# A change to a kernel

A Trainium2 kernel in Tile for eight cores. Each change is traced through the code before it is run; then its result is given, and at the end why.

## The inputs

From the reference program:

~~~python
kernel_name = 'mk_prb_d1_jaxref_r2_a3d7d2'
~~~

The reference program's inputs, by name, type and shape, before any split over the cores:

~~~text
L0_attn_x: bfloat16 [4, 2048, 512]
L0_attn_g: bfloat16 [512]
L0_attn_Wqkv: bfloat16 [512, 1536]
L0_attn_Wo: bfloat16 [512, 512]
L0_ffn_wg: bfloat16 [512, 128]
L0_ffn_we: bfloat16 [128, 512, 512]
~~~

## The kernel

This version passes the check below.

~~~python
import ml_dtypes
import numpy as np
import concourse.bass as bass
import concourse.tile as tile
from concourse import mybir
from concourse.libnrt import ArmIdentity, get_dma_mask_from_physical
F32 = mybir.dt.float32
BF = mybir.dt.bfloat16
F16 = mybir.dt.float16
I32 = mybir.dt.int32
U32 = mybir.dt.uint32
ALU = mybir.AluOpType
ACTF = mybir.ActivationFunctionType
AX = mybir.AxisListType
GROUPS = [list(range(8))]
SCALE = 1.0 / (32.0 ** 0.5)
SHIFT = 20.0
RC = 224
def input_shard_spec():
    return {"L0_ffn_we": (("core_a", "core_b", "hbm"), None, None)}
def _consts():
    i = np.arange(128)
    h = np.zeros((128, 6, 128), np.float16)
    h[:, 0] = i[None, :]
    h[:, 1] = np.eye(128)
    h[:, 2] = i[None, :] > i[:, None]
    h[:, 3] = (i[None, :] > i[:, None]) & (i[None, :] // 8 == i[:, None] // 8)
    h[:, 4] = 1
    h[:, 5] = i[None, :] <= i[:, None]
    ir = np.zeros((16, 8, 32), np.float16)
    for r in range(8):
        ir[:, r, :16] = 1024 * r * np.eye(16)
        ir[:, r, 16:] = RC * r * np.eye(16)
    b = np.concatenate([np.eye(128), np.ones((128, 128))], 1).astype(ml_dtypes.bfloat16)
    tok = (i[:, None] + 128 * np.arange(8)[None, :]).astype(np.float32)
    m = np.repeat((i[None, :] < i[:, None]).astype(np.int8)[:, None, :], 4, 1)
    return h, ir, b, tok, m
def kernel(tc, ins, outs):
    nc = tc.nc
    xf = ins["L0_attn_x"].rearrange("b s d -> (b s) d")
    out = outs[0].rearrange("b s d -> (b s) d")
    g_d, wqkv_d, wo_d = ins["L0_attn_g"], ins["L0_attn_Wqkv"], ins["L0_attn_Wo"]
    wg_d, we_d = ins["L0_ffn_wg"], ins["L0_ffn_we"]
    pid = nc.partition_id()
    with tc.sbuf_pool(name="per", bufs=1) as per, \
         tc.sbuf_pool(name="wk", bufs=3) as wk, \
         tc.tile_pool(name="dr", bufs=1, space=bass.MemoryType.DRAM) as dr, \
         tc.psum_pool(name="psS", bufs=2) as psS, \
         tc.psum_pool(name="psT", bufs=1) as psT, \
         tc.psum_pool(name="psM", bufs=2) as psM, \
         tc.psum_pool(name="psO", bufs=1) as psO:
        def P(shape, dt, name):
            return per.tile(shape, dt, name=name, tag=name)
        wep_cm = tc.sbuf_pool(name="wep", bufs=6)
        wep = wep_cm.__enter__()
        wyb_cm = tc.sbuf_pool(name="wyb", bufs=1)
        wyb = wyb_cm.__enter__()
        ea_cm = tc.sbuf_pool(name="ea", bufs=1)
        ea = ea_cm.__enter__()
        def E(shape, dt, name):
            return ea.tile(shape, dt, name=name, tag=name)
        x9 = P([128, 9, 512], BF, "x9")
        warm = E([1, 1], F32, "warm")
        nc.vector.memset(warm[:], 0.0)
        nc.scalar.activation(out=warm[:], in_=warm[:], func=ACTF.Exp)
        wg = E([128, 4, 129], BF, "wg")
        nc.scalar.dma_start(out=wg[:, :, 0:128], in_=wg_d[:, :].rearrange("(c p) e -> p c e", p=128))
        h_np, ir_np, b_np, tok_np, m_np = _consts()
        cb = P([128, 256], BF, "cb")
        nc.scalar.dma_start(out=cb[:], in_=nc.inline_tensor(b_np, name="const_b")[:, :])
        pidu = P([128, 1], U32, "pidu")
        nc.gpsimd.dma_start(out=pidu[:], in_=nc.partition_id_tensor[:, :].to_broadcast([128, 1]))
        ch = P([128, 6, 128], F16, "ch")
        nc.gpsimd.dma_start(out=ch[:], in_=nc.inline_tensor(h_np, name="const_h")[:, :, :])
        tokL = P([128, 8], F32, "tokL")
        nc.gpsimd.dma_start(out=tokL[:], in_=nc.inline_tensor(tok_np, name="const_tok")[:, :])
        IR = E([16, 8, 32], F16, "IR")
        nc.gpsimd.dma_start(out=IR[:], in_=nc.inline_tensor(ir_np, name="const_ir")[:, :, :])
        msk = P([128, 4, 128], mybir.dt.int8, "msk")
        nc.gpsimd.dma_start(out=msk[:], in_=nc.inline_tensor(m_np, name="const_m")[:, :, :])
        for a, b in ((1, 3), (3, 5), (5, 7), (7, 9)):
            n = (b - a) * 128
            nc.sync.dma_start(
                out=x9[:, a:b, :],
                in_=xf[bass.ds(pid * 1024 + (a - 1) * 128, n), :].rearrange("(t p) d -> p t d", p=128))
        last = nc.sync.dma_start(out=x9[:, 0, :], in_=xf[bass.ds(((pid * 8 + 63) % 64) * 128, 128), :])
        gb = P([128, 4], BF, "gb")
        wqr = E([128, 4, 1536], BF, "wqr")
        wo = P([128, 4, 512], BF, "wo")
        with tc.issue_after(last.ins):
            with nc.allow_non_contiguous_dma(reason="512 gains, once"):
                nc.sync.dma_start(out=gb[:], in_=g_d[:].rearrange("(c p) -> p c", p=128))
            nc.sync.dma_start(out=wqr[:], in_=wqkv_d[:, :].rearrange("(c p) e -> p c e", p=128))
            lastw = nc.sync.dma_start(out=wo[:], in_=wo_d[:, :].rearrange("(c p) e -> p c e", p=128))
        zero = E([128, 512], BF, "zero")
        nc.vector.memset(zero[:], 0.0)
        SBs = [dr.tile([8 * RC, 512], BF, name=f"SB{h}") for h in range(2)]
        wes = []
        with tc.issue_after(lastw.ins):
            def we_load(e):
                we = wep.tile([128, 4, 512], BF, name="we", tag="we")
                with tc.issue_after(lastw.ins):
                    nc.sync.dma_start(out=we[:], in_=we_d[e, :, :].rearrange("(c p) f -> p c f", p=128))
                return we
            for e in range(16):
                wes.append(we_load(e) if e < 6 else (lambda e=e: we_load(e)))
            zfs = [nc.sync.dma_start(out=S[:].rearrange("(p k) d -> p k d", p=128), in_=zero[:].unsqueeze(1).to_broadcast([128, RC // 16, 512]))
                   for S in SBs]
        idb, onesb = cb[:, 0:128], cb[:, 128:256]
        iota, idh, up, bd, ones, lo = (ch[:, k, :] for k in range(6))
        nc.vector.memset(wg[:, :, 128:129], -1.0 / 512.0)
        csum = E([128, 128], F32, "csum")
        pcs = psM.tile([128, 128], F32, name="pcs", tag="mm")
        for c in range(4):
            nc.tensor.matmul(pcs[:], lhsT=onesb, rhs=wg[:, c, 0:128], start=c == 0, stop=c == 3)
        nc.vector.tensor_copy(out=csum[:], in_=pcs[:])
        lg = E([128, 8, 128], F32, "lg")
        mx = E([128, 8, 8], F32, "mx")
        ix = P([128, 8, 8], U32, "ix")
        ixf = P([128, 8, 2], F32, "ixf")
        M = E([128, 8, 2, 128], F16, "M")
        MT = E([128, 8, 2, 128], F16, "MT")
        MV = E([128, 8, 2, 2, 128], F16, "MV")
        negm = P([128, 9], F32, "negm")
        rl = P([128, 8, 2], F32, "rl")
        pcn = psO.tile([1, 256], F32, name="pcn", tag="o")
        xts, pgs = [None] * 8, [None] * 2
        def tr(t):
            pt = psS.tile([128, 4, 128], BF, name="ptx", tag="s", padded_shape=[128, 16, 128])
            for c in range(4):
                nc.tensor.transpose(pt[:, c, :], x9[:, t + 1, c * 128:(c + 1) * 128], idb)
            xts[t] = wk.tile([128, 4, 128], BF, name="xt", tag="xt")
            nc.scalar.copy(out=xts[t][:], in_=pt[:])
        def top(a):
            lps = []
            for t in (a, a + 1):
                lp = psM.tile([128, 129], F32, name="lp", tag="mm")
                for c in range(4):
                    nc.tensor.matmul(lp[:], lhsT=xts[t][:, c, :], rhs=wg[:, c, :], start=c == 0, stop=c == 3)
                lps.append(lp)
            for t in (a, a + 1):
                nc.vector.scalar_tensor_tensor(out=lg[:, t, :], in0=csum[:], scalar=lps[t - a][:, 128:129], in1=lps[t - a][:, 0:128],
                                               op0=ALU.mult, op1=ALU.add)
                nc.vector.tensor_copy(out=negm[:, t + 1:t + 2], in_=lps[t - a][:, 128:129])
            for t in (a, a + 1):
                nc.vector.max(out=mx[:, t, :], in_=lg[:, t, :])
            for t in (a, a + 1):
                nc.vector.max_index(out=ix[:, t, :], in_max=mx[:, t, :], in_values=lg[:, t, :])
            nc.vector.tensor_copy(out=ixf[:, a:a + 2, :], in_=ix[:, a:a + 2, 0:2])
            for t in (a, a + 1):
                for c in range(2):
                    m = nc.vector.tensor_scalar(out=M[:, t, c, :], in0=iota, scalar1=ixf[:, t, c:c + 1], scalar2=None, op0=ALU.is_equal)
                    nc.gpsimd.tensor_scalar(out=MV[:, t, c, 0, :], in0=M[:, t, c, :], scalar1=tokL[:, t:t + 1], scalar2=None, op0=ALU.mult)
            return m
        def count(t):
            nc.tensor.matmul(pcn[:], lhsT=ones[:, 0:1], rhs=M[:, t].rearrange("p c e -> p (c e)"), start=t == 0, stop=t == 7)
        def rank(t):
            pr = psT.tile([128, 256], F32, name="pr", tag="tr")
            for j in range(t + 1):
                nc.tensor.matmul(pr[:], lhsT=up if j == t else ones, rhs=M[:, j].rearrange("p c e -> p (c e)"), start=j == 0, stop=j == t)
            for c in range(2):
                junk = wk.tile([128, 128], F16, name="junk", tag="junk")
                nc.vector.scalar_tensor_tensor(out=junk[:], in0=pr[:, c * 128:(c + 1) * 128], scalar=1.0, in1=M[:, t, c, :],
                                               op0=ALU.mult, op1=ALU.mult, accum_out=rl[:, t, c:c + 1])
        pmts = []
        def mtr(q):
            pm = psS.tile([128, 4, 128], F16, name="pmt", tag="s", padded_shape=[128, 16, 128])
            for k in range(4 * q, 4 * q + 4):
                nc.tensor.transpose(pm[:, k - 4 * q, :], M[:, k // 2, k % 2, :], idh)
            nc.scalar.copy(out=MT[:, 2 * q:2 * q + 2].rearrange("p t c e -> p (t c) e"), in_=pm[:])
        cnt = E([1, 258], F16, "cnt")
        nc.vector.memset(cnt[:, 256:258], 0.0)
        cnta = E([1, 8, 258], F16, "cnta")
        tot = E([1, 16], F32, "tot")
        wlt = E([1, 8, 4], F16, "wlt")
        pidf = P([128, 1], F32, "pidf")
        nc.vector.tensor_copy(out=pidf[:], in_=pidu[:])
        nc.vector.memset(wlt[:], 0.0)
        nc.vector.tensor_scalar(out=wlt[:, :, 0], in0=iota[0:1, 0:8], scalar1=pidf[0:1, :], scalar2=None, op0=ALU.is_lt)
        nc.vector.tensor_scalar(out=wlt[:, :, 3], in0=iota[0:1, 0:8], scalar1=pidf[0:1, :], scalar2=None, op0=ALU.is_lt)
        nc.vector.memset(wlt[:, :, 1], 1.0)
        nco = E([128, 3, 2], F16, "nco")
        nc.vector.memset(nco[:, 2, 0:1], 0.0)
        offs = E([128, 2], F16, "offs")
        pos = P([128, 16], F32, "pos")
        rlv = rl[:].rearrange("p t c -> p (t c)")
        with tc.manual_schedule(engines={mybir.EngineType.PE, mybir.EngineType.DVE}):
            tr(0)
            tr(1)
            for p in range(4):
                if p < 3:
                    tr(2 * p + 2)
                if p:
                    rank(2 * p - 2)
                if p < 3:
                    tr(2 * p + 3)
                lastm = top(2 * p)
                if p:
                    rank(2 * p - 1)
                    count(2 * p - 2)
                    count(2 * p - 1)
                if p > 1:
                    mtr(p - 2)
            count(6)
            count(7)
            lasta = nc.scalar.copy(out=cnt[:, 0:256], in_=pcn[:])
            nc.vector.tensor_reduce(out=tot[:], in_=pcn[:].rearrange("p (k o e) -> p o k e", k=2, o=16), axis=AX.XY, op=ALU.add)
            nc.vector.tensor_reduce(out=cnt[:, 256:257], in_=tot[:], axis=AX.X, op=ALU.max)
            pnc = psM.tile([128, 2], F32, name="pnc", tag="mm")
            for c in range(2):
                for t in range(8):
                    nc.tensor.matmul(pnc[:, c:c + 1], lhsT=M[:, t, c, :], rhs=ones[:, 0:1], start=t == 0, stop=t == 7)
            rank(6)
            mtr(2)
            nc.vector.tensor_copy(out=nco[:, 0, :], in_=pnc[:, 0:1].to_broadcast([128, 2]))
            nc.vector.tensor_copy(out=nco[:, 1, :], in_=pnc[:, 1:2].to_broadcast([128, 2]))
            nc.vector.tensor_copy(out=nco[:, 2, 1:2], in_=pnc[:, 0:1])
            rank(7)
            mtr(3)
            pof = psO.tile([128, 2], F32, name="pof", tag="o")
            nc.tensor.matmul(pof[:], lhsT=bd, rhs=nco[:, 0, :], start=True, stop=False)
            nc.tensor.matmul(pof[:], lhsT=bd, rhs=nco[:, 1, :], start=False, stop=False)
            nc.tensor.matmul(pof[:], lhsT=idh, rhs=nco[:, 2, :], start=False, stop=True)
            nc.vector.tensor_copy(out=offs[:], in_=pof[:])
            plo = psO.tile([128, 16], F32, name="plo", tag="o")
            for k in range(16):
                nc.tensor.matmul(plo[:, k:k + 1], lhsT=MT[:, k // 2, k % 2, :], rhs=offs[:, k % 2:k % 2 + 1], start=True, stop=True)
            nc.vector.scalar_tensor_tensor(out=pos[:], in0=plo[:], scalar=1.0, in1=rlv, op0=ALU.add, op1=ALU.add)
            far = E([128, 16], F32, "far")
            nc.vector.tensor_scalar(out=far[:], in0=pos[:], scalar1=float(RC), scalar2=16384.0, op0=ALU.is_gt, op1=ALU.mult)
            nc.vector.tensor_tensor(out=pos[:], in0=pos[:], in1=far[:], op=ALU.add)
            for k in range(0, 16, 2):
                nc.vector.tensor_scalar(out=MV[:, k // 2, 0, 1, :], in0=M[:, k // 2, 0, :], scalar1=pos[:, k:k + 1], scalar2=None, op0=ALU.mult)
                nc.scalar.activation(out=MV[:, k // 2, 1, 1, :], in_=M[:, k // 2, 1, :], func=ACTF.Copy, scale=pos[:, k + 1:k + 2])
        with tc.collective(replica_groups=GROUPS, shared_outs=[cnta[:]], sems=1) as cc:
            (rs,) = cc.sems
            inc = cc.remote_dma_broadcast_einops(cnta[:], cnt[:], remote_sem=rs, repeat="R p f -> S p R f")
            cc.wait_inc(rs, inc, acquire=[cnta[:]])
        pba = psO.tile([128, 2], F32, name="pba", tag="o")
        for r in range(8):
            nc.tensor.matmul(pba[:], lhsT=cnta[0:1, r, 0:128], rhs=wlt[0:1, r, 0:2], start=r == 0, stop=False)
        for r in range(8):
            nc.tensor.matmul(pba[:], lhsT=cnta[0:1, r, 128:256], rhs=wlt[0:1, r, 2:4], start=False, stop=r == 7)
        basec = E([128, 2], F16, "basec")
        nc.vector.tensor_copy(out=basec[:], in_=pba[:])
        plc = psO.tile([128, 16], F32, name="plc", tag="o")
        for k in range(16):
            nc.tensor.matmul(plc[:, k:k + 1], lhsT=MT[:, k // 2, k % 2, :], rhs=basec[:, k % 2:k % 2 + 1], start=True, stop=True)
        loc = P([128, 16], F32, "loc")
        nc.vector.tensor_tensor(out=loc[:], in0=plc[:], in1=rlv, op=ALU.add)
        pTa = psT.tile([128, 128], F32, name="pTa", tag="tr")
        pTb = psO.tile([128, 128], F32, name="pTb", tag="o")
        for k in range(16):
            oh = wk.tile([128, 128], F16, name="oh", tag="oh")
            nc.vector.tensor_scalar(out=oh[:], in0=iota, scalar1=loc[:, k:k + 1], scalar2=None, op0=ALU.is_equal)
            nc.tensor.matmul(pTa[:], lhsT=MV[:, k // 2, k % 2, 0, :], rhs=oh[:], start=k == 0, stop=k == 15)
            nc.tensor.matmul(pTb[:], lhsT=MV[:, k // 2, k % 2, 1, :], rhs=oh[:], start=k == 0, stop=k == 15)
        tb = E([128, 2, 128], F16, "tb")
        nc.scalar.copy(out=tb[:, 0, :], in_=pTa[:])
        nc.vector.tensor_copy(out=tb[:, 1, :], in_=pTb[:])
        tbr = E([16, 8, 256], F16, "tbr")
        with tc.collective(replica_groups=GROUPS, shared_outs=[tbr[:]], sems=1) as cc:
            (rs,) = cc.sems
            inc = cc.remote_dma_broadcast_einops(tbr[:], tb[:].rearrange("p a s -> p (a s)"), remote_sem=rs,
                                                 rearrange="R (S p) f -> S p R f")
            cc.wait_inc(rs, inc, acquire=[tbr[:]])
        occ = E([16, 8, 128], F16, "occ")
        nc.vector.tensor_scalar(out=occ[:], in0=tbr[:, :, 128:256], scalar1=0.0, scalar2=None, op0=ALU.is_gt)
        pix = psO.tile([128, 32], F32, name="pix", tag="o")
        for r in range(8):
            nc.tensor.matmul(pix[:], lhsT=occ[:, r, :], rhs=IR[:, r, :], start=r == 0, stop=False)
            nc.tensor.matmul(pix[:, 0:16], lhsT=tbr[:, r, 0:128], rhs=idh[0:16, 0:16], start=False, stop=False)
            nc.tensor.matmul(pix[:, 16:32], lhsT=tbr[:, r, 128:256], rhs=idh[0:16, 0:16], start=False, stop=r == 7)
        idx = P([128, 16], I32, "idx")
        nc.vector.tensor_copy(out=idx[:], in_=pix[:, 0:16])
        dix = P([128, 16], I32, "dix")
        nc.vector.tensor_scalar(out=dix[:], in0=pix[:, 16:32], scalar1=-1.0, scalar2=None, op0=ALU.add)
        tmax = E([1, 1], F32, "tmax")
        nc.vector.tensor_reduce(out=tmax[:], in_=cnta[:, :, 256:257].rearrange("p r o -> p (r o)"), axis=AX.X, op=ALU.max)
        fli = P([1, 1], I32, "fli")
        nc.vector.tensor_scalar(out=fli[:], in0=tmax[:], scalar1=float(RC), scalar2=None, op0=ALU.is_gt)
        tmh = E([1, 1], F16, "tmh")
        nc.vector.tensor_scalar(out=tmh[:], in0=tmax[:], scalar1=float(RC), scalar2=None, op0=ALU.is_gt)
        pfl = psO.tile([128, 1], F32, name="pfl", tag="o")
        nc.tensor.matmul(pfl[:], lhsT=ones[0:1, :], rhs=tmh[:], start=True, stop=True)
        flc = P([128, 1], F32, "flc")
        nc.vector.tensor_copy(out=flc[:], in_=pfl[:])
        own = P([128, 8, 2], U32, "own")
        nc.vector.tensor_scalar(out=own[:], in0=ix[:, :, 0:2], scalar1=4, scalar2=None, op0=ALU.logical_shift_right)
        half = P([128, 8, 2], U32, "half")
        nc.vector.tensor_scalar(out=half[:], in0=ix[:, :, 0:2], scalar1=3, scalar2=1, op0=ALU.logical_shift_right, op1=ALU.bitwise_and)
        rif = P([128, 16], F32, "rif")
        nc.vector.tensor_copy(out=rif[:], in_=own[:].rearrange("p t c -> p (t c)"))
        hfl = P([128, 16], F32, "hfl")
        nc.vector.tensor_copy(out=hfl[:], in_=half[:].rearrange("p t c -> p (t c)"))
        nc.vector.scalar_tensor_tensor(out=rif[:], in0=hfl[:], scalar=8.0, in1=rif[:], op0=ALU.mult, op1=ALU.add)
        nc.vector.scalar_tensor_tensor(out=rif[:], in0=rif[:], scalar=float(RC), in1=pos[:], op0=ALU.mult, op1=ALU.add)
        nc.vector.tensor_scalar(out=rif[:], in0=rif[:], scalar1=-1.0, scalar2=float(16 * RC - 1), op0=ALU.add, op1=ALU.min)
        cif = P([128, 16], F32, "cif")
        nc.vector.tensor_scalar(out=cif[:], in0=loc[:], scalar1=127.0, scalar2=float(16 * RC), op0=ALU.min, op1=ALU.add)
        nc.vector.scalar_tensor_tensor(out=cif[:], in0=ixf[:].rearrange("p t c -> p (t c)"), scalar=128.0, in1=cif[:], op0=ALU.mult, op1=ALU.add)
        nc.vector.tensor_tensor(out=cif[:], in0=cif[:], in1=rif[:], op=ALU.subtract)
        ci = P([128, 16], I32, "ci")
        nc.vector.scalar_tensor_tensor(out=ci[:], in0=cif[:], scalar=flc[:], in1=rif[:], op0=ALU.mult, op1=ALU.add)
        def rsq(o, v, eps, n):
            a = wk.tile([128, n], F32, name="rsa", tag="rsa")
            h = wk.tile([128, n], I32, name="rsh", tag="rsh")
            nc.vector.tensor_scalar(out=a[:], in0=v, scalar1=eps, scalar2=None, op0=ALU.add)
            nc.vector.tensor_scalar(out=h[:], in0=a[:].bitcast(I32), scalar1=1, scalar2=None, op0=ALU.arith_shift_right)
            nc.vector.tensor_scalar(out=o.bitcast(I32), in0=h[:], scalar1=-1.0, scalar2=float(0x5f3759df), op0=ALU.mult, op1=ALU.add)
            b = wk.tile([128, n], F32, name="rsb", tag="rsb")
            for _ in range(2):
                nc.vector.scalar_tensor_tensor(out=b[:], in0=o, scalar=-0.5, in1=o, op0=ALU.mult, op1=ALU.mult)
                nc.vector.tensor_tensor(out=b[:], in0=b[:], in1=a[:], op=ALU.mult)
                nc.vector.scalar_tensor_tensor(out=o, in0=b[:], scalar=1.5, in1=o, op0=ALU.add, op1=ALU.mult)
        mv = P([128, 9, 2], F32, "mv")
        rstd = P([128, 9], F32, "rstd")
        nmr = P([128, 9], F32, "nmr")
        ss = P([128, 9], F32, "ss")
        nms = P([128, 9], F32, "nms")
        tmp9 = P([128, 9], F32, "tmp9")
        ssq = P([128, 9], F32, "ssq")
        with tc.issue_after(lasta.ins):
            for i in range(1, 9):
                junk2 = wk.tile([128, 512], BF, name="junk2", tag="junk2", bufs=1)
                nc.scalar.activation(out=junk2[:], in_=x9[:, i, :], func=ACTF.Square, bias=negm[:, i:i + 1], accum_out=ssq[:, i:i + 1])
        with tc.issue_after(lastm.ins):
            st = wk.tile([128, 6], F32, name="st", tag="st")
            nc.vector.bn_stats(out=st[:], in_=x9[:, 0, :])
            nc.vector.bn_aggr(out=mv[:, 0, :], in_=st[:])
        va = mv[:, :, 1]
        nc.vector.tensor_scalar(out=mv[:, 1:9, 1], in0=ssq[:, 1:9], scalar1=1.0 / 512.0, scalar2=None, op0=ALU.mult)
        nc.vector.tensor_scalar(out=negm[:, 0:1], in0=mv[:, 0, 0:1], scalar1=-1.0, scalar2=None, op0=ALU.mult)
        rsq(rstd[:], va, 1e-5, 9)
        nc.vector.tensor_tensor(out=nmr[:], in0=negm[:], in1=rstd[:], op=ALU.mult)
        nc.vector.tensor_tensor(out=tmp9[:], in0=rstd[:], in1=rstd[:], op=ALU.mult)
        nc.vector.tensor_tensor(out=tmp9[:], in0=tmp9[:], in1=va, op=ALU.mult)
        rsq(ss[:], tmp9[:], 1e-6, 9)
        nc.vector.tensor_tensor(out=ss[:], in0=ss[:], in1=rstd[:], op=ALU.mult)
        nc.vector.tensor_tensor(out=nms[:], in0=negm[:], in1=ss[:], op=ALU.mult)
        gs = P([128, 4], F32, "gs")
        nc.vector.tensor_copy(out=gs[:], in_=gb[:])
        wq = P([128, 4, 1536], F16, "wq")
        for c in range(4):
            with tc.issue_after(lasta.ins):
                nc.scalar.activation(out=wq[:, c, :], in_=wqr[:, c, :], func=ACTF.Copy, scale=gs[:, c:c + 1])
        xaT = P([128, 4, 1152], F16, "xaT")
        for n, i in enumerate((1, 2, 3, 4, 5, 6, 7, 8, 0)):
            xa = wk.tile([128, 512], F16, name="xa", tag="xa")
            nc.gpsimd.tensor_scalar(out=xa[:], in0=x9[:, i, :], scalar1=ss[:, i:i + 1], scalar2=nms[:, i:i + 1],
                                    op0=ALU.mult, op1=ALU.add)
            pxa = psS.tile([128, 4, 128], F16, name="pxa", tag="s", padded_shape=[128, 16, 128])
            for c in range(4):
                nc.tensor.transpose(pxa[:, c, :], xa[:, c * 128:(c + 1) * 128], idh)
            nc.scalar.copy(out=xaT[:, :, i * 128:(i + 1) * 128], in_=pxa[:])
        nrv = P([128, 8], F32, "nrv")
        nc.vector.tensor_tensor(out=nrv[:], in0=mx[:, :, 0], in1=rstd[:, 1:9], op=ALU.mult)
        nc.vector.tensor_scalar(out=nrv[:], in0=nrv[:], scalar1=-1.0, scalar2=None, op0=ALU.mult)
        Zg = P([128, 8], F32, "Zg")
        for t in range(8):
            ej = wk.tile([128, 128], F32, name="ej", tag="ej")
            nc.scalar.activation(out=ej[:], in_=lg[:, t, :], func=ACTF.Exp, bias=nrv[:, t:t + 1], scale=rstd[:, t + 1:t + 2],
                                 accum_out=Zg[:, t:t + 1])
        p2 = P([128, 8], F32, "p2")
        nc.vector.tensor_tensor(out=p2[:], in0=mx[:, :, 1], in1=rstd[:, 1:9], op=ALU.mult)
        nc.vector.tensor_tensor(out=p2[:], in0=p2[:], in1=nrv[:], op=ALU.add)
        nc.scalar.activation(out=p2[:], in_=p2[:], func=ACTF.Exp)
        p1 = P([128, 8], F32, "p1")
        nc.vector.reciprocal(out=p1[:], in_=Zg[:])
        nc.vector.tensor_tensor(out=p2[:], in0=p2[:], in1=p1[:], op=ALU.mult)
        den = P([128, 8], F32, "den")
        nc.vector.tensor_tensor(out=den[:], in0=p1[:], in1=p2[:], op=ALU.add)
        nc.vector.tensor_scalar(out=den[:], in0=den[:], scalar1=1.1920928955078125e-07, scalar2=None, op0=ALU.max)
        nc.vector.reciprocal(out=den[:], in_=den[:])
        gw = P([128, 8, 2], F32, "gw")
        nc.vector.tensor_tensor(out=gw[:, :, 0], in0=p1[:], in1=den[:], op=ALU.mult)
        nc.vector.tensor_tensor(out=gw[:, :, 1], in0=p2[:], in1=den[:], op=ALU.mult)
        nc.vector.scalar_tensor_tensor(out=gw[:].rearrange("p t c -> p (t c)"), in0=loc[:], scalar=128.0, in1=gw[:].rearrange("p t c -> p (t c)"),
                                       op0=ALU.is_lt, op1=ALU.mult)
        ea_cm.__exit__(None, None, None)
        GB = dr.tile([16 * RC + 16384, 512], BF, name="GB")
        YB = wyb.tile([128, 16, 512], BF, name="YB", tag="YB")
        scat = []
        e0 = 0
        for n in (2, 2, 4, 4, 4):
            m2 = wk.tile([128, n, 2], F32, name="m2", tag="m2")
            r2 = wk.tile([128, n], F32, name="r2", tag="r2")
            pys = []
            for k in range(n):
                e = e0 + k
                G = wk.tile([128, 512], BF, name="G", tag="G", bufs=4)
                nc.gpsimd.indirect_dma_start(out=G[:], out_offset=None, in_=xf[:, :], in_offset=bass.IndirectOffsetOnAxis(ap=idx[:, e:e + 1], axis=0))
                st = wk.tile([128, 6], F32, name="st", tag="st")
                nc.vector.bn_stats(out=st[:], in_=G[:])
                nc.vector.bn_aggr(out=m2[:, k, :], in_=st[:])
                Xn = wk.tile([128, 512], BF, name="Xn", tag="Xn", bufs=5)
                nc.vector.tensor_scalar(out=Xn[:], in0=G[:], scalar1=m2[:, k, 0:1], scalar2=None, op0=ALU.subtract)
                pys.append(Xn)
            rsq(r2[:], m2[:, :, 1], 1e-5, n)
            for k in range(n):
                e = e0 + k
                we = wes[e]() if callable(wes[e]) else wes[e]
                pt = (psO if e % 2 else psT).tile([128, 4, 128], BF, name="pt", tag="o" if e % 2 else "tr")
                for c in range(4):
                    nc.tensor.transpose(pt[:, c, :], pys[k][:, c * 128:(c + 1) * 128], idb)
                XT = wk.tile([128, 4, 128], BF, name="XT", tag="XT")
                nc.scalar.copy(out=XT[:], in_=pt[:])
                py = psM.tile([128, 512], F32, name="py", tag="mm")
                for c in range(4):
                    nc.tensor.matmul(py[:], lhsT=XT[:, c, :], rhs=we[:, c, :], start=c == 0, stop=c == 3)
                nc.scalar.activation(out=YB[:, e, :], in_=py[:], func=ACTF.Copy, scale=r2[:, k:k + 1])
                sc = nc.gpsimd.indirect_dma_start(out=SBs[e // 8][:, :], out_offset=bass.IndirectOffsetOnAxis(ap=dix[:, e:e + 1], axis=0), in_=YB[:, e, :],
                                                  in_offset=None, bounds_check=8 * RC - 1, oob_is_err=False)
                for o in scat[e // 8 * 8:]:
                    tc.declare_no_dep(sc.ins, o.ins, reason="experts send disjoint rows")
                tc.add_manual_dep(sc.ins, zfs[e // 8].ins.name, mybir.DependencyInfo(mybir.DependencyClass.Sync, mybir.DependencyReason.DATA), reason="zero fill first")
                scat.append(sc)
            e0 += n
            if e0 in (8, 16):
                h = e0 // 8 - 1
                with tc.collective(replica_groups=GROUPS, shared_outs=[GB[:]], sems=1) as cc:
                    (rs,) = cc.sems
                    inc = cc.remote_dma_broadcast_einops(GB[8 * RC * h:8 * RC * (h + 1), :].rearrange("(n r) d -> n (r d)", r=8),
                                                         SBs[h][:].rearrange("(n r) d -> n (r d)", r=8),
                                                         remote_sem=rs, rearrange="R (S i) n -> S (R i) n", exact_deps=True)
                    for o in scat[8 * h:]:
                        tc.add_manual_dep(cc.last_trigger.ins, o.ins.name, mybir.DependencyInfo(mybir.DependencyClass.Sync, mybir.DependencyReason.DATA),
                                          reason="all rows")
                    cc.wait_inc(rs, inc, acquire=[GB[:]])
        over = nc.gpsimd.value_load(fli[0:1, 0:1])
        with tc.If(over > 0):
            with tc.collective(replica_groups=GROUPS, shared_outs=[GB[:]], sems=1) as cc:
                (rs,) = cc.sems
                YD = GB[16 * RC:16 * RC + 16384, :].rearrange("(r e p) f -> r e p f", r=8, e=16)
                inc = 0
                for q in range(4):
                    inc += cc.remote_dma_broadcast_einops(YD[:, 4 * q:4 * q + 4].rearrange("r e p f -> p r e f"), YB[:, 4 * q:4 * q + 4, :],
                                                          remote_sem=rs, repeat="R p e f -> S p R e f", exact_deps=True)
                cc.wait_inc(rs, inc, acquire=[GB[:]])
        wyb_cm.__exit__(None, None, None)
        wep_cm.__exit__(None, None, None)
        par = P([128, 1], F32, "par")
        odd = P([128, 1], U32, "odd")
        nc.vector.tensor_scalar(out=odd[:], in0=pidu[:], scalar1=1, scalar2=None, op0=ALU.bitwise_and)
        nc.vector.tensor_copy(out=par[:], in_=odd[:])
        nc.vector.tensor_scalar(out=par[:], in0=par[:], scalar1=1.0, scalar2=1e30, op0=ALU.subtract, op1=ALU.mult)
        shf = P([128, 1], F32, "shf")
        nc.vector.memset(shf[:], -SHIFT)
        qT = P([128, 4, 1024], BF, "qT")
        kT = P([128, 4, 1152], BF, "kT")
        V = P([128, 9, 16, 33], BF, "V")
        nc.gpsimd.memset(V[:, :, :, 32:33], 1.0)
        def big():
            return psS.tile([128, 512], F32, name="pq", tag="s", padded_shape=[128, 1024])
        for (lo_, hi_) in ((128, 640), (640, 1152), (0, 128)):
            n = hi_ - lo_
            for hg in range(4):
                if lo_:
                    pq = big()
                    for c in range(4):
                        nc.tensor.matmul(pq[:], lhsT=wq[:, c, hg * 128:(hg + 1) * 128], rhs=xaT[:, c, lo_:hi_], start=c == 0, stop=c == 3)
                    nc.scalar.copy(out=qT[:, hg, lo_ - 128:hi_ - 128], in_=pq[:])
                pk = big()
                for c in range(4):
                    nc.tensor.matmul(pk[:, 0:n], lhsT=wq[:, c, 512 + hg * 128:512 + (hg + 1) * 128], rhs=xaT[:, c, lo_:hi_], start=c == 0, stop=c == 3)
                nc.vector.tensor_copy(out=kT[:, hg, lo_:hi_], in_=pk[:, 0:n])
        for i in range(9):
            pv = big()
            for c in range(4):
                nc.tensor.matmul(pv[:], lhsT=xaT[:, c, i * 128:(i + 1) * 128], rhs=wq[:, c, 1024:1536], start=c == 0, stop=c == 3)
            nc.scalar.copy(out=V[:, i, :, 0:32], in_=pv[:].rearrange("p (h d) -> p h d", h=16))
        oA = P([128, 8, 16, 32], BF, "oA")
        Zall = P([128, 16, 8], F32, "Zall")
        def attention(t):
            vd = wk.tile([128, 16, 33], BF, name="vd", tag="vd")
            nc.vector.tensor_tensor(out=vd[:], in0=V[:, t], in1=V[:, t + 1], op=ALU.subtract)
            for u in range(2):
                po = psO.tile([128, 8, 33], F32, name="po", tag="o")
                for w in range(2):
                    sp = psS.tile([128, 2, 2, 2, 128], F32, name="sp", tag="s")
                    for hh in range(2):
                        hg = 2 * u + hh
                        for pc_ in range(2):
                            k0 = (t + pc_) * 128
                            for r in range(2):
                                rr = slice(64 * w + 32 * r, 64 * w + 32 * r + 32)
                                nc.tensor.matmul(sp[:, r, hh, pc_, :], lhsT=kT[rr, hg, k0:k0 + 128], rhs=qT[rr, hg, t * 128:(t + 1) * 128],
                                                 start=True, stop=True)
                    if t == 0:
                        for r in range(2):
                            nc.vector.tensor_scalar(out=sp[:, r, :, 0], in0=sp[:, r, :, 0], scalar1=par[:], scalar2=None, op0=ALU.add)
                    nc.vector.copy_predicated(out=sp[:, :, :, 1, :], mask=msk[:].rearrange("p (r h) q -> p r h q", r=2), data=sp[:, :, :, 0, :])
                    pe = wk.tile([128, 2, 2, 128], BF, name="pe", tag="pe", bufs=4)
                    nc.scalar.activation(out=pe[:], in_=sp[:, :, :, 1, :], func=ACTF.Exp, bias=shf[:], scale=SCALE)
                    pu = wk.tile([128, 2, 2, 128], BF, name="pu", tag="pu", bufs=4)
                    nc.gpsimd.affine_select(out=pu[:].rearrange("p r h q -> p (r h) q"), in_=pe[:].rearrange("p r h q -> p (r h) q"),
                                            pattern=[[0, 4], [-1, 128]], compare_op=ALU.is_gt, fill=0.0, base=0, channel_multiplier=1)
                    for hh in range(2):
                        for r in range(2):
                            h = (2 * u + hh) * 4 + 2 * w + r
                            s = hh * 4 + 2 * w + r
                            nc.tensor.matmul(po[:, s, :], lhsT=pe[:, r, hh, :], rhs=V[:, t + 1, h, :], start=True, stop=False)
                            nc.tensor.matmul(po[:, s, :], lhsT=pu[:, r, hh, :], rhs=vd[:, h, :], start=False, stop=True)
                k = 2 * t + u
                nc.vector.reciprocal(out=Zall[:, k, :], in_=po[:, :, 32])
                nc.vector.tensor_tensor(out=oA[:, t, 8 * u:8 * u + 8, :], in0=po[:, :, 0:32],
                                        in1=Zall[:, k, :].unsqueeze(2).to_broadcast([128, 8, 32]), op=ALU.mult)
        bigp_cm = tc.sbuf_pool(name="bigp", bufs=1)
        bigp = bigp_cm.__enter__()
        bigs = [bigp.tile([128, 8, 2, 512], BF, name=f"big{q}", tag=f"big{q}") for q in range(4)]
        fin = bigp.tile([128, 8, 512], BF, name="fin", tag="fin")
        phys = {ArmIdentity(k, n=128).logical: k for k in range(128)}
        is0 = pid == 0
        def combine(t):
            i = t + 1
            R = wk.tile([128, 512], F32, name="R", tag="R")
            rp = wk.tile([128, 1], F32, name="rp", tag="rp")
            nc.vector.tensor_scalar(out=rp[:], in0=rstd[:, i:i + 1], scalar1=1.0, scalar2=None, op0=ALU.add)
            nc.scalar.activation(out=R[:], in_=x9[:, i, :], func=ACTF.Identity, scale=rp[:], bias=nmr[:, i:i + 1])
            pt = psT.tile([128, 4, 128], BF, name="pt", tag="tr")
            for c in range(4):
                nc.tensor.transpose(pt[:, c, :], oA[:, t].rearrange("p h d -> p (h d)")[:, c * 128:(c + 1) * 128], idb)
            oT = wk.tile([128, 4, 128], BF, name="oT", tag="oT")
            nc.scalar.copy(out=oT[:], in_=pt[:])
            pf = psM.tile([128, 512], F32, name="pf", tag="mm")
            for c in range(4):
                nc.tensor.matmul(pf[:], lhsT=oT[:, c, :], rhs=wo[:, c, :], start=c == 0, stop=False)
            for c in range(2):
                y = bigp.tile([128, 512], BF, name="y", tag="y", bufs=16)
                nc.gpsimd.indirect_dma_start(out=y[:], out_offset=None, in_=GB[:, :], in_offset=bass.IndirectOffsetOnAxis(ap=ci[:, 2 * t + c:2 * t + c + 1], axis=0))
                dg = wk.tile([128, 128], BF, name="dg", tag="dg")
                nc.vector.tensor_scalar(out=dg[:], in0=idb, scalar1=gw[:, t, c:c + 1], scalar2=None, op0=ALU.mult)
                nc.tensor.matmul(pf[:], lhsT=dg[:], rhs=y[:], start=False, stop=c == 1)
            nc.vector.tensor_tensor(out=fin[:, t, :], in0=pf[:], in1=R[:], op=ALU.add)
        for t in range(8):
            attention(t)
            combine(t)
        NG, TG = 4, 2
        with tc.collective(replica_groups=GROUPS, shared_outs=[b[:] for b in bigs], sems=NG) as cc:
            for q in range(NG):
                for arm in tc.SwitchCoreId([mybir.EngineType.Pool], n=128):
                    r = arm.logical % 8
                    dst = phys[arm.logical - r]
                    msk_ = get_dma_mask_from_physical(int(arm), dst)
                    cc.remote_dma(bigs[q][:, r], fin[:, q * TG:(q + 1) * TG, :], remote_sem=cc.sems[q],
                                  pid=ArmIdentity(dst, n=128).pa.pnc, routing_id=arm.pa.rid, dma_engine_mask=msk_)
                    if r == 0:
                        tot = sum(bin(get_dma_mask_from_physical(phys[arm.logical + j], int(arm))).count("1") for j in range(8))
                        cc.wait_inc(cc.sems[q], tot, acquire=[bigs[q][:]])
        for q in range(NG):
            for r in range(8):
                nc.sync.dma_start(out=out[r * 1024 + q * 256:r * 1024 + (q + 1) * 256, :].rearrange("(t p) d -> p t d", p=128), in_=bigs[q][:, r], cond=is0)
        bigp_cm.__exit__(None, None, None)
~~~

## The check

Each version is built for the chip and then run in the instruction-level simulator with its race detector on. The run must end, and the outputs must be finite and agree with the reference within bounds. A version can fail by a data race, a semaphore race, a deadlock, NaN or inf, wrong values, a read of memory that it has not written, or a refusal by the build. The simulator fills memory that was never written with NaN and refuses most reads of bytes that still belong to an earlier tile. Tile gives a tile its slot at its first write; tiles of one tag take their slots in the order in which the code first writes them, while other ready work may be reordered; a deadlock over slots is found when the kernel is built.

## Change 1, to the kernel above

~~~diff
--- before.py
+++ after.py
@@ -16,6 +16,7 @@
 SCALE = 1.0 / (32.0 ** 0.5)
 SHIFT = 20.0
 RC = 224
+ZROW = 16 * RC + 16384
 def input_shard_spec():
     return {"L0_ffn_we": (("core_a", "core_b", "hbm"), None, None)}
 def _consts():
@@ -93,7 +94,7 @@
             nc.sync.dma_start(out=wqr[:], in_=wqkv_d[:, :].rearrange("(c p) e -> p c e", p=128))
             lastw = nc.sync.dma_start(out=wo[:], in_=wo_d[:, :].rearrange("(c p) e -> p c e", p=128))
         zero = E([128, 512], BF, "zero")
-        nc.vector.memset(zero[:], 0.0)
+        nc.gpsimd.memset(zero[:], 0.0)
         SBs = [dr.tile([8 * RC, 512], BF, name=f"SB{h}") for h in range(2)]
         wes = []
         with tc.issue_after(lastw.ins):
@@ -104,8 +105,6 @@
                 return we
             for e in range(16):
                 wes.append(we_load(e) if e < 6 else (lambda e=e: we_load(e)))
-            zfs = [nc.sync.dma_start(out=S[:].rearrange("(p k) d -> p k d", p=128), in_=zero[:].unsqueeze(1).to_broadcast([128, RC // 16, 512]))
-                   for S in SBs]
         idb, onesb = cb[:, 0:128], cb[:, 128:256]
         iota, idh, up, bd, ones, lo = (ch[:, k, :] for k in range(6))
         nc.vector.memset(wg[:, :, 128:129], -1.0 / 512.0)
@@ -122,6 +121,8 @@
         MT = E([128, 8, 2, 128], F16, "MT")
         MV = E([128, 8, 2, 2, 128], F16, "MV")
         negm = P([128, 9], F32, "negm")
+        zrow = P([1, 512], BF, "zrow")
+        nc.vector.memset(zrow[:], 0.0)
         rl = P([128, 8, 2], F32, "rl")
         pcn = psO.tile([1, 256], F32, name="pcn", tag="o")
         xts, pgs = [None] * 8, [None] * 2
@@ -130,7 +131,7 @@
             for c in range(4):
                 nc.tensor.transpose(pt[:, c, :], x9[:, t + 1, c * 128:(c + 1) * 128], idb)
             xts[t] = wk.tile([128, 4, 128], BF, name="xt", tag="xt")
-            nc.scalar.copy(out=xts[t][:], in_=pt[:])
+            xts.append(nc.scalar.copy(out=xts[t][:], in_=pt[:]))
         def top(a):
             lps = []
             for t in (a, a + 1):
@@ -242,7 +243,15 @@
         for r in range(8):
             nc.tensor.matmul(pba[:], lhsT=cnta[0:1, r, 128:256], rhs=wlt[0:1, r, 2:4], start=False, stop=r == 7)
         basec = E([128, 2], F16, "basec")
-        nc.vector.tensor_copy(out=basec[:], in_=pba[:])
+        bcopy = nc.vector.tensor_copy(out=basec[:], in_=pba[:])
+        zfs = []
+        def zfill(after):
+            S = SBs[len(zfs)]
+            z = nc.sync.dma_start(out=S[:].rearrange("(p k) d -> p k d", p=128), in_=zero[:].unsqueeze(1).to_broadcast([128, RC // 16, 512]))
+            tc.add_manual_dep(z.ins, after.ins.name, mybir.DependencyInfo(mybir.DependencyClass.Sync, mybir.DependencyReason.DATA),
+                              reason="keep the DMA queues clear for the exchange")
+            zfs.append(z)
+        zfill(bcopy)
         plc = psO.tile([128, 16], F32, name="plc", tag="o")
         for k in range(16):
             nc.tensor.matmul(plc[:, k:k + 1], lhsT=MT[:, k // 2, k % 2, :], rhs=basec[:, k % 2:k % 2 + 1], start=True, stop=True)
@@ -265,7 +274,8 @@
                                                  rearrange="R (S p) f -> S p R f")
             cc.wait_inc(rs, inc, acquire=[tbr[:]])
         occ = E([16, 8, 128], F16, "occ")
-        nc.vector.tensor_scalar(out=occ[:], in0=tbr[:, :, 128:256], scalar1=0.0, scalar2=None, op0=ALU.is_gt)
+        ocmp = nc.vector.tensor_scalar(out=occ[:], in0=tbr[:, :, 128:256], scalar1=0.0, scalar2=None, op0=ALU.is_gt)
+        zfill(ocmp)
         pix = psO.tile([128, 32], F32, name="pix", tag="o")
         for r in range(8):
             nc.tensor.matmul(pix[:], lhsT=occ[:, r, :], rhs=IR[:, r, :], start=r == 0, stop=False)
@@ -275,33 +285,6 @@
         nc.vector.tensor_copy(out=idx[:], in_=pix[:, 0:16])
         dix = P([128, 16], I32, "dix")
         nc.vector.tensor_scalar(out=dix[:], in0=pix[:, 16:32], scalar1=-1.0, scalar2=None, op0=ALU.add)
-        tmax = E([1, 1], F32, "tmax")
-        nc.vector.tensor_reduce(out=tmax[:], in_=cnta[:, :, 256:257].rearrange("p r o -> p (r o)"), axis=AX.X, op=ALU.max)
-        fli = P([1, 1], I32, "fli")
-        nc.vector.tensor_scalar(out=fli[:], in0=tmax[:], scalar1=float(RC), scalar2=None, op0=ALU.is_gt)
-        tmh = E([1, 1], F16, "tmh")
-        nc.vector.tensor_scalar(out=tmh[:], in0=tmax[:], scalar1=float(RC), scalar2=None, op0=ALU.is_gt)
-        pfl = psO.tile([128, 1], F32, name="pfl", tag="o")
-        nc.tensor.matmul(pfl[:], lhsT=ones[0:1, :], rhs=tmh[:], start=True, stop=True)
-        flc = P([128, 1], F32, "flc")
-        nc.vector.tensor_copy(out=flc[:], in_=pfl[:])
-        own = P([128, 8, 2], U32, "own")
-        nc.vector.tensor_scalar(out=own[:], in0=ix[:, :, 0:2], scalar1=4, scalar2=None, op0=ALU.logical_shift_right)
-        half = P([128, 8, 2], U32, "half")
-        nc.vector.tensor_scalar(out=half[:], in0=ix[:, :, 0:2], scalar1=3, scalar2=1, op0=ALU.logical_shift_right, op1=ALU.bitwise_and)
-        rif = P([128, 16], F32, "rif")
-        nc.vector.tensor_copy(out=rif[:], in_=own[:].rearrange("p t c -> p (t c)"))
-        hfl = P([128, 16], F32, "hfl")
-        nc.vector.tensor_copy(out=hfl[:], in_=half[:].rearrange("p t c -> p (t c)"))
-        nc.vector.scalar_tensor_tensor(out=rif[:], in0=hfl[:], scalar=8.0, in1=rif[:], op0=ALU.mult, op1=ALU.add)
-        nc.vector.scalar_tensor_tensor(out=rif[:], in0=rif[:], scalar=float(RC), in1=pos[:], op0=ALU.mult, op1=ALU.add)
-        nc.vector.tensor_scalar(out=rif[:], in0=rif[:], scalar1=-1.0, scalar2=float(16 * RC - 1), op0=ALU.add, op1=ALU.min)
-        cif = P([128, 16], F32, "cif")
-        nc.vector.tensor_scalar(out=cif[:], in0=loc[:], scalar1=127.0, scalar2=float(16 * RC), op0=ALU.min, op1=ALU.add)
-        nc.vector.scalar_tensor_tensor(out=cif[:], in0=ixf[:].rearrange("p t c -> p (t c)"), scalar=128.0, in1=cif[:], op0=ALU.mult, op1=ALU.add)
-        nc.vector.tensor_tensor(out=cif[:], in0=cif[:], in1=rif[:], op=ALU.subtract)
-        ci = P([128, 16], I32, "ci")
-        nc.vector.scalar_tensor_tensor(out=ci[:], in0=cif[:], scalar=flc[:], in1=rif[:], op0=ALU.mult, op1=ALU.add)
         def rsq(o, v, eps, n):
             a = wk.tile([128, n], F32, name="rsa", tag="rsa")
             h = wk.tile([128, n], I32, name="rsh", tag="rsh")
@@ -320,7 +303,7 @@
         nms = P([128, 9], F32, "nms")
         tmp9 = P([128, 9], F32, "tmp9")
         ssq = P([128, 9], F32, "ssq")
-        with tc.issue_after(lasta.ins):
+        with tc.issue_after(xts[-1].ins):
             for i in range(1, 9):
                 junk2 = wk.tile([128, 512], BF, name="junk2", tag="junk2", bufs=1)
                 nc.scalar.activation(out=junk2[:], in_=x9[:, i, :], func=ACTF.Square, bias=negm[:, i:i + 1], accum_out=ssq[:, i:i + 1])
@@ -347,12 +330,43 @@
         xaT = P([128, 4, 1152], F16, "xaT")
         for n, i in enumerate((1, 2, 3, 4, 5, 6, 7, 8, 0)):
             xa = wk.tile([128, 512], F16, name="xa", tag="xa")
-            nc.gpsimd.tensor_scalar(out=xa[:], in0=x9[:, i, :], scalar1=ss[:, i:i + 1], scalar2=nms[:, i:i + 1],
+            (nc.vector if n < 3 else nc.gpsimd).tensor_scalar(out=xa[:], in0=x9[:, i, :], scalar1=ss[:, i:i + 1], scalar2=nms[:, i:i + 1],
                                     op0=ALU.mult, op1=ALU.add)
             pxa = psS.tile([128, 4, 128], F16, name="pxa", tag="s", padded_shape=[128, 16, 128])
             for c in range(4):
                 nc.tensor.transpose(pxa[:, c, :], xa[:, c * 128:(c + 1) * 128], idh)
             nc.scalar.copy(out=xaT[:, :, i * 128:(i + 1) * 128], in_=pxa[:])
+        tmax = E([1, 1], F32, "tmax")
+        nc.vector.tensor_reduce(out=tmax[:], in_=cnta[:, :, 256:257].rearrange("p r o -> p (r o)"), axis=AX.X, op=ALU.max)
+        fli = P([1, 1], I32, "fli")
+        nc.vector.tensor_scalar(out=fli[:], in0=tmax[:], scalar1=float(RC), scalar2=None, op0=ALU.is_gt)
+        tmh = E([1, 1], F16, "tmh")
+        nc.vector.tensor_scalar(out=tmh[:], in0=tmax[:], scalar1=float(RC), scalar2=None, op0=ALU.is_gt)
+        pfl = psO.tile([128, 1], F32, name="pfl", tag="o")
+        nc.tensor.matmul(pfl[:], lhsT=ones[0:1, :], rhs=tmh[:], start=True, stop=True)
+        flc = P([128, 1], F32, "flc")
+        nc.vector.tensor_copy(out=flc[:], in_=pfl[:])
+        own = P([128, 8, 2], U32, "own")
+        nc.vector.tensor_scalar(out=own[:], in0=ix[:, :, 0:2], scalar1=4, scalar2=None, op0=ALU.logical_shift_right)
+        half = P([128, 8, 2], U32, "half")
+        nc.vector.tensor_scalar(out=half[:], in0=ix[:, :, 0:2], scalar1=3, scalar2=1, op0=ALU.logical_shift_right, op1=ALU.bitwise_and)
+        rif = P([128, 16], F32, "rif")
+        nc.vector.tensor_copy(out=rif[:], in_=own[:].rearrange("p t c -> p (t c)"))
+        hfl = P([128, 16], F32, "hfl")
+        nc.vector.tensor_copy(out=hfl[:], in_=half[:].rearrange("p t c -> p (t c)"))
+        nc.vector.scalar_tensor_tensor(out=rif[:], in0=hfl[:], scalar=8.0, in1=rif[:], op0=ALU.mult, op1=ALU.add)
+        nc.vector.scalar_tensor_tensor(out=rif[:], in0=rif[:], scalar=float(RC), in1=pos[:], op0=ALU.mult, op1=ALU.add)
+        nc.vector.tensor_scalar(out=rif[:], in0=rif[:], scalar1=-1.0, scalar2=float(16 * RC - 1), op0=ALU.add, op1=ALU.min)
+        cif = P([128, 16], F32, "cif")
+        nc.vector.tensor_scalar(out=cif[:], in0=loc[:], scalar1=127.0, scalar2=float(16 * RC), op0=ALU.min, op1=ALU.add)
+        nc.vector.scalar_tensor_tensor(out=cif[:], in0=ixf[:].rearrange("p t c -> p (t c)"), scalar=128.0, in1=cif[:], op0=ALU.mult, op1=ALU.add)
+        nc.vector.tensor_tensor(out=cif[:], in0=cif[:], in1=rif[:], op=ALU.subtract)
+        nc.vector.scalar_tensor_tensor(out=cif[:], in0=cif[:], scalar=flc[:], in1=rif[:], op0=ALU.mult, op1=ALU.add)
+        nc.vector.tensor_scalar(out=hfl[:], in0=loc[:], scalar1=128.0, scalar2=None, op0=ALU.is_ge)
+        nc.vector.tensor_scalar(out=rif[:], in0=cif[:], scalar1=-1.0, scalar2=float(ZROW), op0=ALU.mult, op1=ALU.add)
+        nc.vector.tensor_tensor(out=rif[:], in0=rif[:], in1=hfl[:], op=ALU.mult)
+        ci = P([128, 16], I32, "ci")
+        nc.vector.tensor_tensor(out=ci[:], in0=cif[:], in1=rif[:], op=ALU.add)
         nrv = P([128, 8], F32, "nrv")
         nc.vector.tensor_tensor(out=nrv[:], in0=mx[:, :, 0], in1=rstd[:, 1:9], op=ALU.mult)
         nc.vector.tensor_scalar(out=nrv[:], in0=nrv[:], scalar1=-1.0, scalar2=None, op0=ALU.mult)
@@ -378,7 +392,8 @@
         nc.vector.scalar_tensor_tensor(out=gw[:].rearrange("p t c -> p (t c)"), in0=loc[:], scalar=128.0, in1=gw[:].rearrange("p t c -> p (t c)"),
                                        op0=ALU.is_lt, op1=ALU.mult)
         ea_cm.__exit__(None, None, None)
-        GB = dr.tile([16 * RC + 16384, 512], BF, name="GB")
+        GB = dr.tile([16 * RC + 16384 + 1, 512], BF, name="GB")
+        nc.gpsimd.dma_start(out=GB[ZROW:ZROW + 1, :], in_=zrow[:])
         YB = wyb.tile([128, 16, 512], BF, name="YB", tag="YB")
         scat = []
         e0 = 0
~~~

### Trace

1. Hunks, in the diff's order.
- `ZROW = 16 * RC + 16384` = 3584 + 16384 = 19968.
- `zero` (ea pool, 1024 B) is cleared by GpSimd instead of VectorE.
- Both `zfs` fills leave the `lastw` block.
- New `zrow` [1,512] BF in `per`, cleared by VectorE.
- `xts.append(...)` stores each copy instruction after the eight tiles.
- `bcopy`, `zfill`, `zfill(bcopy)`: SB0 is filled after the first exchange.
- `ocmp`, `zfill(ocmp)`: SB1 is filled after the second exchange.
- The block `tmax` to `ci` moves below the `xaT` loop.
- The Squares are tied to `xts[-1]` instead of `lasta`.
- `xa` for n < 3 goes to VectorE.
- `ci` gains a redirect to ZROW.
- `GB` gains one row, written by a Pool DMA.

2. `zero`: the memset is GpSimd into SBUF, which is legal. Its only readers are the two fills, and they are Tile-tracked reads of the same tile. `ea_cm.__exit__` comes after both fills in the code, so the release covers them. The broadcast shape [128, 14, 512] matches 8·224 = 1792 = 128·14 rows.

3. Does each `zfill` pick the right buffer? The first call sees `len(zfs)` = 0 and takes SB0; the second sees 1 and takes SB1. `add_manual_dep(z.ins, after.ins.name, ...)` has the argument order of the existing `add_manual_dep(sc.ins, zfs[e // 8].ins.name, ...)`, where the scatter is the later one. So the fill waits for `bcopy` or `ocmp`. Scatters for e = 0 and e = 7 use `zfs[0]`, and e = 8 and 15 use `zfs[1]`; both exist by then. The Sync edge from every scatter to its fill stands, and `cc.last_trigger` still waits for all eight scatters of its half. SB is thus zeroed, then scattered into, then sent.

4. Can the held fills stall the SP queue in a cycle? `bcopy` needs `pba`, which needs `cnta`, hence `cnt` and the first exchange. These need x9, wg, the constants and the router work; the x9 loads precede the fills in code and depend on nothing later. `ocmp` needs `tbr`, which needs the tables from MV and `loc`; again no SP transfer behind a fill is required. The loads of `we` for e = 6 to 15 come later and wait on `wep` slots, freed by matmuls of earlier experts whose loads do not depend on them. The chain runs one way.

5. `xts`: it starts as eight entries; `tr(0)` sets `xts[0]` and appends at index 8, `tr(7)` at index 15. `top(a)` reads `xts[0..7]`, which stay tiles. `xts[-1]` is the ScalarE copy of `tr(7)`, on the same engine as the Squares.

6. Squares may now precede the `pmt` and `cnt` copies on ScalarE. Could that deadlock under the manual PE order? Square 8 needs `negm[:, 8]` from `top(6)`. On PE, `top(6)` comes after `rank(4)` and after `mtr(0)`, whose transposes take a `psS` slot released by an earlier `ptx` copy. `mtr(0)`'s own copy frees a slot needed only by `mtr(2)`, after `top(6)`. `mtr(1)` likewise follows `top(6)`. So nothing in front of `top(6)` waits for a copy queued behind Square 8. `junk2` has one slot, written by one engine only.

7. VectorE `xa` for i = 1, 2, 3: one BF SBUF tensor, two F32 [128,1] pointer scalars of equal dtype, F16 output. All start at partition 0, so the two-quadrant hazard does not arise. `ss` and `nms` are written above. The three `xa` slots are written in code order, and reuse at n = 3 waits for the transposes of n = 0.

8. The moved block: `tmax`, `tmh` are E tiles and remain above `ea_cm.__exit__`. Tag `o` sequence was pix, pfl, then `pt` of odd experts; it is unchanged, since the `xaT` loop uses only `psS`. First readers are `value_load(fli...)` and the gather by `ci`, both far below. No reader was left above the new place: `own`, `half`, `cif` are used only inside the block.

9. The index arithmetic: `cif` becomes flc·(cif − rif) + rif. Then `hfl` is overwritten with `loc >= 128`, after its last use in `rif`. `rif` becomes 19968 − cif, times hfl. `ci` = cif + rif. For loc = 5, hfl = 0 and ci = cif. For loc = 130, ci = 19968. All integers lie well under 2^24, so fp32 is exact. The weight mask `loc < 128` is the complement, so a redirected token gets a zero weight on a zero row: finite.

10. Bounds: GB now has 16·224 + 16384 + 1 = 19969 rows, so index 19968 is the last. `YD` still slices 3584 to 19967. Peers write rows 0 to 3583, or the YD rows; none touches row 19968.

11. Is row 19968 written and ordered before the gathers? `zrow` is memset by VectorE, then `nc.gpsimd.dma_start(out=GB[ZROW:ZROW + 1, :], in_=zrow[:])` moves [1,512] BF to [1,512] BF. Pool program order alone would not suffice, because the Trainium skill's DMA page says a later DMA may read stale bytes until the earlier semaphore is met. Here the gather's `in_=GB[:, :]` covers the row, so the tracked read-after-write supplies that wait, either directly or through `acquire=[GB[:]]`, a later write of the whole tile. The second collective keeps the first half's rows by the same whole-tile acquire, so it does not wipe earlier contents.

12. The first GB collective now has a local prior write. By data that DMA needs only `zrow`, so a readiness signal's wait for it adds no data dependence on a peer.

13. Space, padded to 32 B per partition. `per`: 76128 with zrow's 1024. `wk`: 44832. `wep` 24576, `wyb` 16384, `ea` 47840. First phase: 209760. Last phase with `bigp` (65536 + 8192 + 16384 = 90112): 211072. The Trainium skill's SBUF page gives about 208 KiB usable. It fits with about 1,800 B left, though the margin is thin. PSUM is unaltered.

14. Forecast: no fault followed through. The riskiest new access is the gather of row 19968, closed by the `gpsimd.dma_start` into that row together with the `GB[:, :]` source. Next is the 1 KiB growth, closed by the sum in step 13. The version is expected to pass.

Verdict before the run: it passes the check (chance of passing: 85 in 100).

### Result

The version passed the check.

## Why change 1 passed

A near version produced NaN or inf:

~~~text
concourse.bass_interp.WorkerFailure: Worker process crashed during simulation: 4 (exit code 1), 8 (exit code 1)
Worker 4 raised bass_rust.NonfiniteError: SB0_159 has 52736 nan elements, 45.982142857142854%
(The other workers' errors are in this exception's `raised`, and on stderr.)
~~~

From that version to this one:

~~~diff
--- before.py
+++ after.py
@@ -94,4 +94,6 @@
             nc.sync.dma_start(out=wqr[:], in_=wqkv_d[:, :].rearrange("(c p) e -> p c e", p=128))
             lastw = nc.sync.dma_start(out=wo[:], in_=wo_d[:, :].rearrange("(c p) e -> p c e", p=128))
+        zero = E([128, 512], BF, "zero")
+        nc.gpsimd.memset(zero[:], 0.0)
         SBs = [dr.tile([8 * RC, 512], BF, name=f"SB{h}") for h in range(2)]
         wes = []
@@ -242,5 +244,13 @@
             nc.tensor.matmul(pba[:], lhsT=cnta[0:1, r, 128:256], rhs=wlt[0:1, r, 2:4], start=False, stop=r == 7)
         basec = E([128, 2], F16, "basec")
-        nc.vector.tensor_copy(out=basec[:], in_=pba[:])
+        bcopy = nc.vector.tensor_copy(out=basec[:], in_=pba[:])
+        zfs = []
+        def zfill(after):
+            S = SBs[len(zfs)]
+            z = nc.sync.dma_start(out=S[:].rearrange("(p k) d -> p k d", p=128), in_=zero[:].unsqueeze(1).to_broadcast([128, RC // 16, 512]))
+            tc.add_manual_dep(z.ins, after.ins.name, mybir.DependencyInfo(mybir.DependencyClass.Sync, mybir.DependencyReason.DATA),
+                              reason="keep the DMA queues clear for the exchange")
+            zfs.append(z)
+        zfill(bcopy)
         plc = psO.tile([128, 16], F32, name="plc", tag="o")
         for k in range(16):
@@ -265,5 +275,6 @@
             cc.wait_inc(rs, inc, acquire=[tbr[:]])
         occ = E([16, 8, 128], F16, "occ")
-        nc.vector.tensor_scalar(out=occ[:], in0=tbr[:, :, 128:256], scalar1=0.0, scalar2=None, op0=ALU.is_gt)
+        ocmp = nc.vector.tensor_scalar(out=occ[:], in0=tbr[:, :, 128:256], scalar1=0.0, scalar2=None, op0=ALU.is_gt)
+        zfill(ocmp)
         pix = psO.tile([128, 32], F32, name="pix", tag="o")
         for r in range(8):
@@ -418,4 +429,5 @@
                 for o in scat[e // 8 * 8:]:
                     tc.declare_no_dep(sc.ins, o.ins, reason="experts send disjoint rows")
+                tc.add_manual_dep(sc.ins, zfs[e // 8].ins.name, mybir.DependencyInfo(mybir.DependencyClass.Sync, mybir.DependencyReason.DATA), reason="zero fill first")
                 scat.append(sc)
             e0 += n
~~~

The place that could most easily break is the send buffer. Both fills left the `lastw` block, and the scatters write only the rows that hold a token, while the collective sends all of `SBs[h]`. `zfill(bcopy)` and `zfill(ocmp)` now write all 8·224 = 1792 rows of SB0 and SB1. The Sync edge from each scatter to `zfs[e // 8]` puts the zeros first, and `cc.last_trigger` waits for the scatters.

The near version has no `zero`, no fills and no such edge. Its message names SB0: 52736 NaN elements are 103 rows of 512, and 45.98% of 114688 elements, which is 224 rows, one receiver's slice. So 121 rows of that slice were written and 103 were not. Likely the broadcast's read of that slice raised it; the message names no instruction. SB1 has the same gap by the code; no run shows it failing.

The deciding rule is the check's: the simulator fills unwritten memory with NaN. In the kernel before the change, the fills from `zero`, placed in the code after the first six `we` loads, with the same edge from the scatters, protected these rows.

On a chip. No chip run of this version is shown, and a pass in the simulator leaves that open.

The trace in hindsight. Step 3 decided it: each fill finds its own buffer and precedes the scatters, so "SB is thus zeroed, then scattered into, then sent".

One false step is 11. Its last sentence says that the second collective keeps the first half's rows "by the same whole-tile acquire". Here `cc.wait_inc` executes nothing and writes no bytes; it makes this core's later reads and writes of GB wait for the count. The zero row is kept safe by the tracked dependency of the gather's `GB[:, :]` on the Pool DMA. The step's last sentence errs in the same way: the first half's rows stay because the second collective writes only `GB[8 * RC * h:8 * RC * (h + 1), :]` with h = 1, and an acquire keeps no contents.

Step 12 rests on a guess about a readiness signal. The recount of step 13 agrees: 76128, 44832, 47840, 209760 and 211072, with about 1,800 bytes left. The result settles, for build and simulator, the space margin and the deadlock doubts of steps 4, 6 and 12.

To carry over. When a zero fill of a sparsely scattered send buffer is moved, check that each half is still filled in full, that the scatters into that half wait for its fill, and that the send, which reads every row, waits for the scatters.
